# A change to a kernel

A Trainium2 kernel in raw Bass. Each change is traced through the code before it is run; then its result is given, and at the end why.

## The inputs

From the reference program:

~~~python
kernel_name = 'mk_gnn_resnorm_d1_gnn_r8_0c3a28'
_drawn_inputs = setup_inputs
def setup_inputs(seed: int=0):
    np.random.seed(seed)
    _w = jnp.asarray
    def _rec_inputs():
        import jax
        import jax.numpy as jnp
        _gk = jax.random.key(seed)
        x = -0.000202 + 1 * jax.random.normal(jax.random.fold_in(_gk, 1), (12500, 128), jnp.float32)
        src = jax.random.randint(jax.random.fold_in(_gk, 2), (200000,), 0, 12500, jnp.int32)
        dst = jnp.minimum((12500 * jax.random.uniform(jax.random.fold_in(_gk, 3), (200000,)) ** 2.0).astype(jnp.int32), 99999)
        _o = jnp.argsort(dst, stable=True)
        src = src[_o]
        dst = dst[_o]
        edge_attr_128 = 7.68618e-05 + 1.00005 * jax.random.normal(jax.random.fold_in(_gk, 11), (200000, 128), jnp.float32)
        return (x, src, dst, edge_attr_128)
    x, src, dst, edge_attr_128 = _rec_inputs()
    def _L0_gnn_setup():
        import jax, jax.numpy as jnp
        import numpy as np
        HIDDEN = 128
        HEADS = 8
        HEAD_DIM = HIDDEN // HEADS
        N_NODES = 6250
        N_EDGES = 62500
        key = jax.random.key(seed)
        ks = jax.random.split(key, 12)
        s = 1.0 / np.sqrt(HIDDEN)
        inp = {'edge_state': jax.random.normal(ks[0], (N_NODES, HIDDEN), jnp.float32), 'lg_edge_index': jax.random.randint(ks[1], (2, N_EDGES), 0, N_NODES, jnp.int64), 'angle_emb': jax.random.normal(ks[2], (N_EDGES, HIDDEN), jnp.float32), 'Wq': jax.random.normal(ks[3], (HIDDEN, HIDDEN), jnp.float32) * s, 'bq': jnp.zeros((HIDDEN,), jnp.float32), 'Wk': jax.random.normal(ks[4], (HIDDEN, HIDDEN), jnp.float32) * s, 'bk': jnp.zeros((HIDDEN,), jnp.float32), 'Wv': jax.random.normal(ks[5], (HIDDEN, HIDDEN), jnp.float32) * s, 'bv': jnp.zeros((HIDDEN,), jnp.float32), 'We': jax.random.normal(ks[6], (HIDDEN, HIDDEN), jnp.float32) * s, 'Wskip': jax.random.normal(ks[7], (HIDDEN, HIDDEN), jnp.float32) * s, 'bskip': jnp.zeros((HIDDEN,), jnp.float32), 'Wbeta': jax.random.normal(ks[8], (3 * HIDDEN, 1), jnp.float32) * s, 'ln_gamma': jnp.ones((HIDDEN,), jnp.float32), 'ln_beta': jnp.zeros((HIDDEN,), jnp.float32)}
        return inp
    _L0_gnn_all = _L0_gnn_setup()
    _L0_gnn_in = {k: v for k, v in _L0_gnn_all.items() if k in ('Wq', 'bq', 'Wk', 'bk', 'Wv', 'bv', 'We', 'Wskip', 'bskip', 'Wbeta', 'ln_gamma', 'ln_beta')}
    del _L0_gnn_all
    return {'x': x, 'src': src, 'dst': dst, 'edge_attr_128': edge_attr_128, 'L0_gnn_Wq': _L0_gnn_in['Wq'], 'L0_gnn_bq': _L0_gnn_in['bq'], 'L0_gnn_Wk': _L0_gnn_in['Wk'], 'L0_gnn_bk': _L0_gnn_in['bk'], 'L0_gnn_Wv': _L0_gnn_in['Wv'], 'L0_gnn_bv': _L0_gnn_in['bv'], 'L0_gnn_We': _L0_gnn_in['We'], 'L0_gnn_Wskip': _L0_gnn_in['Wskip'], 'L0_gnn_bskip': _L0_gnn_in['bskip'], 'L0_gnn_Wbeta': _L0_gnn_in['Wbeta'], 'L0_gnn_ln_gamma': _L0_gnn_in['ln_gamma'], 'L0_gnn_ln_beta': _L0_gnn_in['ln_beta']}
def setup_inputs(seed=0):
    import zlib
    import numpy as np
    out = dict(_drawn_inputs(seed))
    spreads = {'L0_gnn_bq': (0.0, 0.386),
     'L0_gnn_bk': (0.0, 0.8),
     'L0_gnn_bv': (0.0, 0.1),
     'L0_gnn_bskip': (0.0, 0.1),
     'L0_gnn_ln_gamma': (1.0, 0.2),
     'L0_gnn_ln_beta': (0.0, 0.1)}
    factors = {}
    for name, (base, spread) in spreads.items():
        noise = np.random.default_rng([zlib.crc32(name.encode()), seed]).standard_normal(out[name].shape)
        drawn = base * np.exp(spread * noise) if base else spread * noise
        out[name] = jnp.asarray(drawn.astype(out[name].dtype))
    for name, factor in factors.items():
        out[name] = (out[name] * factor).astype(out[name].dtype)
    return out
~~~

## The kernel

This version passes the check below. Parts that the changes do not touch are left out, as marked.

~~~python
import math
from contextlib import ExitStack
import concourse.bass as bass
from concourse import mybir
F32 = mybir.dt.float32
BF16 = mybir.dt.bfloat16
I32 = mybir.dt.int32
ALU = mybir.AluOpType
ACT = mybir.ActivationFunctionType
AX_X = mybir.AxisListType.X
RMAX = bass.bass_isa.ReduceOp.max
P = 128
H = 8
D = 16
C = H * D
N_NODES = 12500
N_EDGES = 200000
TILES_G = 4
EDGES_G = TILES_G * P
TILES_Q = 2 * TILES_G
PAIRS = 2 * -(-N_EDGES // (4 * EDGES_G))
GROUPS = 2 * PAIRS
TILES = GROUPS * TILES_G
EDGES = TILES * P
BLOCKS = 99
ROWS = BLOCKS * P
# ... lines 27 to 29 left out
FP = PAIRS // 2
FK = GROUPS // FP
# ... lines 32 to 83 left out
def build(nc, xT, x, eaT, srcT, dstT, dst, edgeT, w, out):
    ctx = ExitStack()
    with ctx:
        def sb(name, shape, dt=F32):
            return ctx.enter_context(nc.sbuf_tensor(name, shape, dt))
        def ps(name, shape):
            return ctx.enter_context(nc.psum_tensor(name, shape, F32))
        def sem(name):
            return ctx.enter_context(nc.semaphore(name))
        kv_tab = nc.dram_tensor("kv_tab", (ROWS, 2 * C), F32).ap()
# ... lines 94 to 105 left out
        wt = wt_ps[:, 0:2 * TILES_Q * H].rearrange("p (a t h) -> p a t h", a=4, t=TILES_G)
# ... lines 107 to 116 left out
        gamma = sb("gamma", [P, 1])
        beta_ln = sb("beta_ln", [P, 1])
        ident = sb("ident", [P, P])
        ones_f = sb("ones_f", [1, P])
        iota_n = sb("iota_n", [P, P])
        iota_pn = sb("iota_pn", [P, P])
        part_id = sb("part_id", [P, 1])
        zeros = sb("zeros", [P, ZERO_W])
        xt_buf = sb("xt_buf", [P, TSLOTS, TB * P])
        tab_buf = sb("tab_buf", [P, TSLOTS, TB, 2 * C])
        bq_row = sb("bq_row", [1, C])
        src_all = sb("src_all", [P, TILES], I32)
        dst_all = sb("dst_all", [P, TILES], I32)
        neg_rel = sb("neg_rel", [P, TILES])
        first = sb("first", [1, GROUPS])
        first_b = sb("first_b", [P, GROUPS])
        rel_rows = sb("rel_rows", [PAIRS // 2, 2 * PAIR], BF16)
        bad = sb("bad", [P, 4])
        bad_all = sb("bad_all", [P, 1])
        flag = sb("flag", [P, 1], I32)
        lows = sb("lows", [P, PAIRS])
# ... lines 138 to 143 stand in the diff
        hot_ne = sb("hot_ne", [P, 4, EDGES_G])
        dist_en = sb("dist_en", [P, 2, TILES_G, P], BF16)
        hot_en = sb("hot_en", [P, 4, TILES_G, P])
        kve = sb("kve", [P, 4, TILES_G, 2, C])
        prod = sb("prod", [P, 2, EDGES_G])
        logit = sb("logit", [P, TILES * H])
        top = sb("top", [P, 2])
        neg_pair = sb("neg_pair", [1, 1])
        neg_max = sb("neg_max", [1, 2])
        used_b = sb("used_b", [P, PAIRS])
        neg_end = sb("neg_end", [P, 1])
        wv = sb("wv", [P, 4, TILES_G, AC])
        sums = sb("sums", [P, 4, AC])
        ends = sb("ends", [P, 2])
        edge_i = sb("edge_i", [FP, 4, FK], I32)
        edge_f = sb("edge_f", [FP, 4, FK])
        highs = sb("highs", [FP, FK])
        gaps = sb("gaps", [FP, 3, FK])
        unit_end = sb("unit_end", [FP, 1])
        again = sb("again", [FP, FK])
        put_i = sb("put_i", [FP, FK], I32)
        pair_id = sb("pair_id", [FP, PAIRS])
        own = sb("own", [FP, 2, PAIRS])
        own_junk = sb("own_junk", [FP, 2, PAIRS])
        alike = sb("alike", [FP, FK, GROUPS])
        lower = sb("lower", [FP, FK, GROUPS])
        negs = sb("negs", [FP, 2 + FK])
        scales = sb("scales", [FP, 2 + FK])
        firsts = prod[0:FP, :, :].rearrange("p s e -> p (s e)")[:, 0:FK * AC].rearrange("p (k c) -> p k c", k=FK)
        base = kv[0:FP, 0, :, :].rearrange("p t c -> p (t c)")[:, 0:FK * AC].rearrange("p (k c) -> p k c", k=FK)
        g_kve = kve[:, 2, 0, :, :]
        g_kv = kv[:, 0, 0, :]
        g_q = kv[:, 0, 1, 0:C]
# ... lines 177 to 183 left out
        g_own = kve[:, 0, :, :, :].rearrange("p t a c -> p (t a) c")
        g_peers = kve[:, 1, :, :, :].rearrange("p t a c -> p (t a) c")
# ... lines 186 to 188 left out
        g_low = kve[:, 3, :, :, :].rearrange("p t a c -> p (t a c)")[:, 0:BLOCKS * H]
# ... lines 190 to 232 left out
        spot_x = kv[0:FP, 1, :, :].rearrange("p t c -> p (t c)")[:, 0:FK * C].rearrange("p (k c) -> p k c", k=FK)
        h_sum = wv[:, 0, 0, :]
        h_xt = ea[:, 0, 0:P]
        h_xr = kv[:, 0, 0, 0:CG]
        h_mix = kv[:, 1, 0, 0:C]
        h_bent = kv[:, 2, 0, 0:P]
        h_row = kv[:, 3, 0, 0:C]
        h_junk = kv[:, 0, 1, 0:C]
        h_rz = kv[:, 0, 2, 0:H]
        h_gate = kv[:, 1, 2, 0:8]
        h_bn = kv[:, 2, 2, 0:6]
        h_mv = kv[:, 3, 2, 0:2]
        h_var = kv[:, 3, 3, 0:4]
# ... lines 246 to 250 left out
        zeros_ok = sem("zeros_ok")
        ident_ok = sem("ident_ok")
        row_cast = sem("row_cast")
        gate_ok = sem("gate_ok")
        bq_ok = sem("bq_ok")
        w_ok = sem("w_ok")
        xt_ld = [sem(f"xt_ld{s}") for s in range(TSLOTS)]
        tab_mm = sem("tab_mm")
        tab_ev = sem("tab_ev")
        tab_st = [sem(f"tab_st{s}") for s in range(TSLOTS)]
        zero_st = sem("zero_st")
        setup = sem("setup")
        first_mm = sem("first_mm")
        rel_st = sem("rel_st")
        bad_ok = sem("bad_ok")
        flag_ok = sem("flag_ok")
        low_ok = sem("low_ok")
        lows_ok = sem("lows_ok")
        wide_steps = sem("wide_steps")
        spread_ok = sem("spread_ok")
        wide_ok = sem("wide_ok")
        ea_ld = [sem(f"ea_ld{p}") for p in range(2)]
# ... lines 273 to 278 stand in the diff
        maxb_ok = sem("maxb_ok")
        sum_ok = sem("sum_ok")
        hotne_ok = sem("hotne_ok")
        disten_ok = sem("disten_ok")
        negm_ok = sem("negm_ok")
        exp_ok = sem("exp_ok")
        denom_ok = sem("denom_ok")
        rowid_ok = sem("rowid_ok")
        sums_ok = sem("sums_ok")
        kve_ok = sem("kve_ok")
        prod_ok = sem("prod_ok")
        logit_ok = sem("logit_ok")
        top_ok = sem("top_ok")
        negp_ok = sem("negp_ok")
        max_ok = sem("max_ok")
# ... lines 294 to 306 stand in the diff
        firsts_ld = sem("firsts_ld")
        firsts_ok = sem("firsts_ok")
        base_ld = sem("base_ld")
        fix_mm = sem("fix_mm")
        fix_ok = sem("fix_ok")
        fix_st = sem("fix_st")
        sums_st = sem("sums_st")
        rows_ld = [sem(f"rows_ld{p}") for p in range(2)]
        rows_out = [sem(f"rows_out{p}") for p in range(4)]
        spot_ld = sem("spot_ld")
        spot_mm = sem("spot_mm")
        spot_ev = sem("spot_ev")
        spot_out = sem("spot_out")
        xr_mm = sem("xr_mm")
        turn_mm = sem("turn_mm")
        back_mm = sem("back_mm")
        xr_ev = sem("xr_ev")
        gexp_ok = sem("gexp_ok")
        keep_ok = sem("keep_ok")
        unit_ok = sem("unit_ok")
        bend_ok = sem("bend_ok")
        row_ev = sem("row_ev")
# ... lines 329 to 360 left out
        g_get = [sem(f"g_get{k}") for k in range(4)]
        g_go = sem("g_go")
        g_pe = sem("g_pe")
        g_dve = sem("g_dve")
        g_act = sem("g_act")
        store_free = sem("store_free")
        wskip_ok = sem("wskip_ok")
        stats_in = sem("stats_in")
        block = ctx.enter_context(nc.Block())
        kv_rows = kv_tab.rearrange("(r p b) c -> p r (b c)", p=P, b=TB)
        ahead_rows = q_tab[0:Q_AHEAD * UW, :].rearrange("(r p b) c -> p r (b c)", p=P, b=TB)
        sum_rows = sum_tab.rearrange("(b p) c -> p b c", p=P)
        out_rows = out.rearrange("(b p) c -> p b c", p=P)
        dst_line = dst.rearrange("(one e) -> one e", one=1)
        later_rows = sum_tab[1:ROWS, :]
        sum_zero = sum_tab.rearrange("(p j) c -> p (j c)", p=P)
        rounds = PAIRS // ROUND
        tab_banks = [e_ps[0], e_ps[1], q_ps[0], q_ps[1], sum_ps[0], sum_ps[1]]
        G_OWN, G_EXP, G_WV, G_DVE = 4, 18, 20, 23
        H_DVE, H_ACT, H_PE = 14, 10, 3
        at, ready = plan()
        build = query_plan()
# ... lines 383 to 388 stand in the diff
            return at[stage].get(t, [])
        def height(u):
            return P if u < UNITS else FP
        def q_blocks(r):
            return min(2, BLOCKS - 2 * r)
        def q_rows(r):
            b = q_blocks(r)
            return q_tab[r * UW:r * UW + b * P, :].rearrange("(p b) c -> p b c", b=b)
        def unit_sums(u):
            return u_sum[:, u % 4, :, :] if u < UNITS else base[:, 2 * (u - UNITS):2 * (u - UNITS) + 2, :]
        xr_to = sum_ps[0][:, AC:AC + 2 * CG].rearrange("p (k c) -> p k c", k=2)
        turn_to = sum_ps[1][:, AC:AC + UW].rearrange("p (k c) -> p k c", k=2)
        spot_to = e_ps[0][:, 0:FK * FP].rearrange("p (k c) -> p k c", k=FK)
        late_to = e_ps[1][:, 0:UW].rearrange("p (k c) -> p k c", k=2)
        back_step = {u: t for t, us in at["back"].items() for u in us}
        def back_to(u):
            return late_to if back_step[u] >= PAIRS + 2 else turn_to
        @block.sync
        def _(sp):
            for k, name in enumerate(("Wk", "Wv", "Wq")):
                sp.dma_start(w_kvq[:, k * C:(k + 1) * C], w[name]).then_inc(kvq_ld, 16)
            for k, name in enumerate(("bk", "bv", "bq")):
# ... lines 411 to 442 left out
                if r >= Q_AHEAD + 4:
                    sp.wait_ge(qrow_mm, r - Q_AHEAD - 3)
                n = q_blocks(r) * P
                sp.dma_start(xq[:, r % 4, 0:n], xT[:, r * UW:r * UW + n]).then_inc(xq_ld[r % 4], 16)
            def store_queries(r):
                sp.wait_ge(qrow_ev, r - Q_AHEAD + 1)
                sp.dma_start(q_rows(r), q_made[:, r % 4, 0:q_blocks(r), :]).then_inc(qrow_st[r % 4], 16)
            def queries_landed(r):
                sp.wait_ge(qrow_st[r % 4], 16 * len(range(r, Q_AHEAD - 1, -4)))
            def window(g):
                return sp.value_load(dst_all[0:1, g * TILES_G:g * TILES_G + 1], min_val=0, max_val=N_NODES)
            def load_edges(q):
                if q >= 2:
                    sp.wait_ge(e_ok, 2 * q - 2)
                sp.dma_start(ea[:, q % 2, :], eaT[:, q * PAIR:(q + 1) * PAIR]).then_inc(ea_ld[q % 2], 16)
            def load_row(q):
                if q >= 2:
                    sp.wait_ge(hotne_ok, 2 * q - 2)
                sp.dma_start(row_b[:, q % 2, :], rel_row[:, q * PAIR:(q + 1) * PAIR].to_broadcast([P, PAIR])
                             ).then_inc(row_ld[q % 2], 16)
            def load_queries(q):
# ... lines 464 to 470 stand in the diff
            def store(g):
                w0 = window(g)
                if g:
                    sp.wait_ge(sums_st, 16 * g)
                else:
                    sp.wait_ge(zero_st, 32)
                sp.sem_inc(store_free, 1)
                sp.wait_ge(sums_ok, g + 1)
                sp.dma_start(later_rows[bass.ds(w0, KEPT), :], sums[1:1 + KEPT, g % 4, :]).then_inc(sums_st, 16)
            def store_first(q):
                par = q % 2
                sp.dma_start(first_tab[2 * q:2 * q + 2, :].rearrange("(one u) c -> one u c", one=1),
                             sums[0:1, 2 * par:2 * par + 2, :]).then_inc(rows_st[par], 16)
            def load_firsts():
                for p in range(2):
                    sp.wait_ge(rows_st[p], 16 * (PAIRS // 2))
                sp.dma_start(firsts[:, :, :], first_tab.rearrange("(p k) c -> p k c", k=FK)).then_inc(firsts_ld, 16)
            def load_unit(u):
                sp.wait_ge(sums_st, 16 * ready[u])
                if u >= 4:
                    sp.wait_ge(mix_ok, u - 3)
# ... lines 492 to 513 left out
            with sp.If(grouped):
# ... lines 515 to 547 left out
                sp.wait_ge(spot_out, 16 * FK)
# ... lines 549 to 563 left out
            with sp.If(general):
# ... lines 565 to 568 left out
                def tile_load(t):
                    sp.dma_start(g_ea, eaT[:, bass.ds(t * P, P)]).then_inc(g_ld, 16)
                    sp.dma_start(g_dst, dst_line[:, bass.ds(t * P, P)].to_broadcast([P, P])).then_inc(g_ld, 16)
# ... lines 572 to 579 left out
                with sp.Fori(0, OUT_BLOCKS) as b:
# ... lines 581 to 583 left out
                    sp.sem_inc(store_free, 1)
                    sp.dma_start(out[bass.ds(b * P, P), :], h_row).then_inc(h_st, 16)
                    sp.wait_ge(h_st, 16 * b + 16)
                    sp.sem_inc(store_free, 1)
        @block.gpsimd
        def _(pool):
            pool.memset(zeros[:, :], 0.0).then_inc(zeros_ok, 1)
            pool.iota(iota_pn[:, :], [[-1, P]], base=0, channel_multiplier=1,
                      allow_small_or_imprecise_dtypes=True).then_inc(iota_ok, 1)
            pool.iota(iota_n[:, :], [[1, P]], base=0, channel_multiplier=0,
                      allow_small_or_imprecise_dtypes=True).then_inc(iota_ok, 1)
            pool.iota(part_id[:, :], [[0, 1]], base=0, channel_multiplier=1,
                      allow_small_or_imprecise_dtypes=True).then_inc(iota_ok, 1)
            pool.iota(pair_id[:, :], [[1, PAIRS]], base=0, channel_multiplier=-2,
                      allow_small_or_imprecise_dtypes=True).then_inc(iota_ok, 1)
            pool.wait_ge(setup, 9)
            pool.partition_all_reduce(bad_all[:, :], bad[:, 3:4], P, RMAX).then_inc(bad_ok, 1)
            pool.wait_ge(flag_ok, 1)
            grouped = pool.value_load(flag[0:1, 0:1], min_val=0, max_val=1)
            for r in range(TSLOTS):
                pool.wait_ge(tab_st[r], 16 * len(range(r, TAB_ROUNDS, TSLOTS)))
            def gather(q):
                par = q % 2
                for u in range(2):
# ... lines 608 to 621 stand in the diff
                    gather(q)
                pool.wait_ge(kve_ok, kve_count(GROUPS - 3))
                for k in range(FK):
                    pool.indirect_dma_start(
                        out=spot_x[:, k, :], out_offset=None, in_=x[:, :],
                        in_offset=bass.IndirectOffsetOnAxis(ap=edge_i[:, 0, k:k + 1], axis=0),
                    ).then_inc(spot_ld, 16)
                pool.wait_ge(sums_st, 16 * GROUPS)
                for k in range(FK):
                    pool.indirect_dma_start(
                        out=base[:, k, :], out_offset=None, in_=sum_tab[:, :],
                        in_offset=bass.IndirectOffsetOnAxis(ap=edge_i[:, 0, k:k + 1], axis=0),
                    ).then_inc(base_ld, 16)
            pool.wait_ge(wide_steps, 2)
            pool.partition_all_reduce(spread[:, 2:4], spread[:, 0:2], P, RMAX).then_inc(spread_ok, 1)
            with pool.If(grouped):
                pool.wait_ge(put_ok, 1)
                for p in range(4):
                    pool.wait_ge(rows_out[p], 16 * ((UNITS + 3 - p) // 4))
                for k in range(FK):
                    u = UNITS + k // 2
                    if k % 2 == 0:
                        pool.wait_ge(norm_ok, u + 1)
                    pool.indirect_dma_start(
                        out=out[:, :], out_offset=bass.IndirectOffsetOnAxis(ap=put_i[:, k:k + 1], axis=0),
                        in_=u_row[0:FP, u % 4, k % 2, :], in_offset=None, bounds_check=OUT_BLOCKS * P - 1, oob_is_err=False,
# ... lines 648 to 650 left out
            with pool.If(general):
                def tile_rows(t):
                    pool.sem_inc(g_go, 1)
# ... lines 654 to 656 left out
                    pool.sem_inc(g_go, 1)
                    for k, (to, table, col) in enumerate(((g_kv, kv_tab, 0), (g_q, q_tab, 1), (g_old, sum_tab, 1),
                                                          (g_old_max[:, :], max_tab, 1))):
                        pool.indirect_dma_start(
                            out=to, out_offset=None, in_=table[:, :],
# ... lines 662 to 664 left out
                    pool.sem_inc(g_go, 1)
                    for k, (table, of) in enumerate(((sum_tab, g_new), (max_tab, g_max[:, :]))):
                        pool.indirect_dma_start(
                            out=table[:, :], out_offset=bass.IndirectOffsetOnAxis(ap=g_put[:, :], axis=0),
# ... lines 669 to 681 left out
        def _(pe):
# ... lines 683 to 704 left out
            def edge_part(q, par, u, i, first_use):
# ... lines 706 to 708 left out
                if not first_use:
                    pe.wait_ge(kve_ok, kve_count(g - 2))
                for t in range(TILES_G):
                    mm = pe.matmul(e_ps[u][:, t * P:(t + 1) * P],
                                   ea[:, par, (u * TILES_G + t) * P:(u * TILES_G + t + 1) * P], we[:, :],
                                   start=True, stop=True)
                mm.then_inc(e_ok, 1)
            def q_spread(q, par, u, i, first_use):
# ... lines 717 to 722 left out
                for t in range(TILES_G):
# ... lines 724 to 776 left out
            def turn_back(u, t):
# ... lines 778 to 780 left out
                if back_step[u] >= PAIRS + 2:
                    pe.wait_ge(kve_ok, kve_count(GROUPS - 1))
# ... lines 783 to 788 left out
            def node_sums(q, par, u, first_use=False):
# ... lines 790 to 816 left out
                for t in range(TILES_G):
                    mm = pe.matmul(sum_ps[u][:, 0:AC], hot_en[:, s, t, :], wv[:, s, t, :], start=(t == 0),
                                   stop=(t == TILES_G - 1))
# ... lines 820 to 834 left out
            with pe.If(grouped):
# ... lines 836 to 857 left out
                def fix_sums():
                    pe.wait_ge(mask_ok, 2 * FK + 2)
                    pe.wait_ge(prod_ok, GROUPS)
                    pe.wait_ge(firsts_ok, 2)
                    for k in range(FK):
                        for m in range(FK):
                            mm = pe.matmul(q_ps[k // 2][0:FP, (k % 2) * AC:(k % 2 + 1) * AC], alike[:, m, k:GROUPS:FK],
                                           firsts[:, m, :], start=(m == 0), stop=(m == FK - 1))
                        mm.then_inc(fix_mm, 1)
                def spot_turn():
                    pe.wait_ge(spot_ld, 16 * FK)
                    pe.wait_ge(kve_ok, kve_count(GROUPS - 1))
                    for k in range(FK):
                        mm = pe.transpose(spot_to[:, k, :], spot_x[:, k, :], ident[0:FP, 0:FP])
# ... lines 872 to 911 left out
        def _(act):
# ... lines 913 to 918 left out
            def edge_distance(q, u, first_use=False):
# ... lines 920 to 922 left out
                for t in range(TILES_G):
                    last = act.activation(dist_en[:, u, t, :], iota_n[:, :], ACT.Abs,
                                          bias=neg_rel[:, bass.ds(g * TILES_G + t, 1)])
# ... lines 926 to 1033 left out
            def spot_out_of_bank():
                act.wait_ge(spot_mm, 1)
                for v in range(2):
                    u = UNITS + v
                    act.wait_ge(back_mm, u - 7)
                    act.copy(u_xt[:, u % 8, :, 0:FP], spot_to[:, 2 * v:2 * v + 2, :]).then_inc(spot_ev, 1)
            def step(q, par, i, first=None):
# ... lines 1041 to 1051 left out
                if first == 0:
                    act.wait_ge(maxb_ok, 1)
                    act.copy(used_b[:, 0:LAG + 1], neg_ps.to_broadcast([P, LAG + 1])).then_inc(negm_ok, 1)
                weights(q, par, q - LAG + 1 if first is None else 1, first is None or first >= 2)
                edge_one_hot(q, par, 1, first is None or first >= 2)
            with act.If(grouped):
# ... lines 1058 to 1064 left out
                def end_scales():
# ... lines 1066 to 1069 left out
                    act.activation(scales[:, :], negs[:, :], ACT.Exp, scale=-1.0, bias=neg_end[0:FP, :]
# ... lines 1071 to 1116 left out
        def _(dve):
# ... lines 1118 to 1120 left out
            dve.tensor_scalar(ident[:, :], iota_pn[:, :], 0.0, None, ALU.is_equal).then_inc(ident_ok, 1)
# ... lines 1122 to 1125 left out
            def table_rows(r):
                if r >= TSLOTS:
                    dve.wait_ge(tab_st[r % TSLOTS], 16 * (r // TSLOTS))
                for b in range(TB):
                    bank = tab_banks[r % 2 * TB + b]
                    dve.wait_ge(tab_mm, r * TB + b + 1)
                    if r < Q_ROUNDS:
                        dve.tensor_tensor(q_ahead[:, r, b, :], bank[:, 2 * C:3 * C], b_kvq[:, 2 * C:3 * C], ALU.add)
                    dve.tensor_tensor(tab_buf[:, r % TSLOTS, b, :], bank[:, 0:2 * C], b_kvq[:, 0:2 * C], ALU.add
# ... lines 1135 to 1138 left out
            dve.tensor_copy(first[:, :], dst_all[0:1, 0:TILES:TILES_G]).then_inc(setup, 1)
# ... lines 1140 to 1148 left out
            dve.tensor_tensor(rel_rows[:, :].rearrange("p (g e) -> p g e", e=EDGES_G), rows4,
                              rows4[:, :, 0:1].to_broadcast([PAIRS // 2, 4, EDGES_G]),
                              ALU.subtract).then_inc(row_cast, 1)
            for r in range(6, 9):
                table_rows(r)
            rel3 = neg_rel[:, :].rearrange("p (g t) -> p g t", t=TILES_G)
            dve.tensor_tensor(rel3, first_b[:, :].unsqueeze(2).to_broadcast([P, GROUPS, TILES_G]), rel3,
                              ALU.subtract).then_inc(setup, 1)
            dve.memset(bad[:, 2:3], -1.0).then_inc(setup, 1)
            table_rows(9)
            dve.tensor_reduce(highs[:, :], dst_rows_f.rearrange("p (g e) -> p g e", e=EDGES_G), AX_X, ALU.max
                              ).then_inc(setup, 1)
            dve.wait_ge(edge_ld, 16)
            dve.tensor_copy(edge_f[:, :, :], edge_i[:, :, :]).then_inc(gap_ok, 1)
            dve.wait_ge(iota_ok, 4)
            dve.tensor_scalar(unit_end[:, :], part_id[0:FP, :], float(UW), float(UW - 1), ALU.mult, ALU.add).then_inc(gap_ok, 1)
            table_rows(10)
            table_rows(11)
            dve.wait_ge(setup, 7)
            dve.tensor_reduce(bad[:, 0:1], neg_rel[:, :], AX_X, ALU.max).then_inc(low_ok, 1)
            dve.wait_ge(gap_ok, 2)
            dve.tensor_tensor(gaps[:, 2, :], unit_end[:, :].to_broadcast([FP, FK]), edge_f[:, 3, :], ALU.subtract
                              ).then_inc(gap_ok, 1)
# ... lines 1172 to 1183 stand in the diff
            dve.tensor_reduce(bad[:, 1:2], neg_rel[:, :], AX_X, ALU.min, negate=True).then_inc(low_ok, 1)
            dve.wait_ge(low_ok, 3)
            dve.tensor_scalar(bad[:, 1:2], bad[:, 1:2], float(-KEPT), None, ALU.add).then_inc(setup, 1)
            dve.wait_ge(setup, 8)
            dve.tensor_reduce(bad[:, 3:4], bad[:, 0:3], AX_X, ALU.max).then_inc(setup, 1)
            for r in range(15, TAB_ROUNDS):
                table_rows(r)
            dve.memset(eps_b[:, :], EPS).then_inc(eps_ok, 1)
            dve.wait_ge(w_ld, 16 * W_DMAS)
            dve.tensor_tensor(w_out[:, :], wbeta[:, 0, :], wbeta[:, 2, :], ALU.add).then_inc(gate_ok, 1)
            dve.tensor_tensor(w_skip[:, :], wbeta[:, 2, :], wbeta[:, 1, :], ALU.subtract).then_inc(gate_ok, 1)
            dve.wait_ge(gate_ok, 2)
            dve.tensor_tensor_reduce(skip_junk[:, :], wskip[:, 0:C], w_skip[:, :], 1.0, 0.0, ALU.mult, ALU.add,
                                     wskip[:, C:CG]).then_inc(wskip_ok, 1)
            dve.tensor_copy(skip_row[:, 0:C], bskip[0:1, :])
            dve.wait_ge(wskip_ok, 1)
            dve.tensor_tensor_reduce(skip_junk[0:1, :], bskip[0:1, :], w_skip[0:1, :], 1.0, 0.0, ALU.mult, ALU.add,
                                     skip_row[:, C:CG]).then_inc(wskip_ok, 1)
            dve.tensor_copy(bq_row[:, :], b_kvq[0:1, 2 * C:3 * C]).then_inc(bqrow_ok, 1)
            dve.wait_ge(ident_ok, 1)
            dve.tensor_scalar(ident2, ident[:, :], 2.0, None, ALU.mult).then_inc(ident2_ok, 1)
            dve.wait_ge(bad_ok, 1)
            dve.tensor_scalar(flag[:, :], bad_all[:, :], 0.0, None, ALU.is_le).then_inc(flag_ok, 1)
            dve.wait_ge(flag_ok, 1)
            grouped = dve.value_load(flag[0:1, 0:1], min_val=0, max_val=1)
# ... lines 1209 to 1222 stand in the diff
                dve.wait_ge(q_ok, g + 1)
                dve.wait_ge(kve_ok, kve_count(g))
                if not (first_use and par == 0):
                    dve.wait_ge(logit_ok, g - 1)
                dve.tensor_tensor(prod[:, u, :].rearrange("p (t c) -> p t c", c=C),
                                  q_ps[u][:, :].rearrange("p (t c) -> p t c", c=C),
                                  kve[:, s, :, 0, :], ALU.mult).then_inc(prod_ok, 1)
            def logits(q, par, u):
                g = 2 * q + u
                dve.wait_ge(prod_ok, g + 1)
                if q >= ROUND:
                    dve.wait_ge(denom_ok, q - ROUND + 1)
                dve.tensor_reduce(ring[:, q % ROUND, u * (TILES_G * H):(u + 1) * (TILES_G * H)],
                                  prod[:, u, :].rearrange("p (h d) -> p h d", d=D), AX_X, ALU.add).then_inc(logit_ok, 1)
            def pair_top(q, par, reuse=True):
                dve.wait_ge(logit_ok, 2 * q + 2)
                if reuse:
                    dve.wait_ge(topT_ok, q - 1)
                dve.tensor_reduce(top[:, par:par + 1], ring[:, q % ROUND, :], AX_X,
                                  ALU.max).then_inc(top_ok, 1)
                dve.tensor_reduce(lows[:, bass.ds(q, 1)], ring[:, q % ROUND, :], AX_X,
# ... lines 1244 to 1253 left out
            def weighted(q, par, u, reuse):
# ... lines 1255 to 1259 left out
                dve.tensor_tensor(wv[:, s, :, 0:C].rearrange("p t (h d) -> p t h d", d=D),
                                  kve[:, s, :, 1, :].rearrange("p t (h d) -> p t h d", d=D),
                                  wt[:, s, :, :].unsqueeze(3).to_broadcast([P, TILES_G, H, D]),
                                  ALU.mult).then_inc(wv_ok, 1)
            def node_one_hot(q, par, u, i, reuse=True):
# ... lines 1265 to 1269 left out
                dve.tensor_tensor(hot_ne[:, 2 * par + u, :], row_b[:, par, u * EDGES_G:(u + 1) * EDGES_G],
                                  row_id.to_broadcast([P, EDGES_G]), ALU.is_equal).then_inc(hotne_ok, 1)
            def attention(u):
# ... lines 1273 to 1276 left out
                else:
                    dve.wait_ge(fix_ok, FK)
# ... lines 1279 to 1283 left out
                dve.tensor_tensor(by_head, by_head, u_rz[0:m, u % 8, :, :].unsqueeze(3).to_broadcast([m, 2, H, D]),
# ... lines 1285 to 1288 left out
                for k in range(2):
                    last = dve.tensor_tensor_reduce(u_junk[0:m, k, :], rows[0:m, k, 0:C], w_out[0:m, :], 1.0, 0.0, ALU.mult,
                                                    ALU.add, u_gate[0:m, 0, u % 8, k:k + 1])
                last.then_inc(score_ok, 1)
            def gate(u):
                m = height(u)
                dve.wait_ge(gexp_ok, u + 1)
                dve.tensor_scalar(u_gate[0:m, 2, u % 8, :], u_gate[0:m, 1, u % 8, :], 1.0, None, ALU.add).then_inc(gden_ok, 1)
# ... lines 1297 to 1299 left out
                dve.tensor_scalar(u_gate[0:m, 4, u % 8, :], u_gate[0:m, 3, u % 8, :], -1.0, 1.0, ALU.mult, ALU.add
# ... lines 1301 to 1317 left out
            def mix(u):
# ... lines 1319 to 1322 left out
                for k in range(2):
                    last = dve.scalar_tensor_tensor(u_mix[0:m, u % 3, k, :], u_xr[0:m, u % 3, k, 0:C],
                                                    u_gate[0:m, 3, u % 8, k:k + 1], unit_sums(u)[0:m, k, 0:C],
                                                    ALU.mult, ALU.add)
# ... lines 1327 to 1364 left out
            with dve.If(grouped):
                dve.tensor_copy(row_id, part_id[:, :]).then_inc(rowid_ok, 1)
                dve.wait_ge(rowid_ok, 1)
                for k in range(FK):
                    dve.tensor_scalar(alike[:, k, :], first_b[0:FP, :], edge_f[:, 0, k:k + 1], None, ALU.is_equal
                                      ).then_inc(mask_ok, 1)
                    dve.tensor_scalar(lower[:, k, :], first_b[0:FP, :], edge_f[:, 0, k:k + 1], BIG, ALU.is_ge,
                                      ALU.mult).then_inc(mask_ok, 1)
                for c in range(2):
                    dve.tensor_scalar(own[:, c, :], pair_id[:, :], float(c), None, ALU.is_equal).then_inc(mask_ok, 1)
                for q in range(2):
                    for u in range(2):
                        node_one_hot(q, q, u, 0, False)
                for q in range(ROUND):
                    step(q, q % 2, q // 2, q)
                for i in range(1, rounds - 1):
                    for k in range(ROUND):
                        step(ROUND * i + k, k % 2, (ROUND // 2) * i + k // 2)
                for q in range(PAIRS - ROUND, PAIRS):
                    step(q, q % 2, q // 2, ahead=q + 2 < PAIRS)
                pair_max(PAIRS - 2, 0, PAIRS - LAG)
                pair_max(PAIRS - 1, 1, PAIRS - LAG)
                def own_scales():
                    dve.wait_ge(mask_ok, 2 * FK + 2)
# ... lines 1389 to 1399 stand in the diff
                def scale_firsts():
                    dve.wait_ge(scales_ok, 1)
                    dve.wait_ge(firsts_ld, 16)
                    for c in range(2):
                        dve.tensor_scalar(firsts[:, 2 * c:2 * c + 2, :], firsts[:, 2 * c:2 * c + 2, :], scales[:, c:c + 1],
                                          None, ALU.mult).then_inc(firsts_ok, 1)
                    dve.wait_ge(end_ok, 1)
                    dve.tensor_scalar(spread[:, 0:1], neg_end[:, :], -1.0, None, ALU.mult).then_inc(wide_steps, 1)
                def fix_base():
                    dve.wait_ge(base_ld, 16 * FK)
                    for k in range(FK):
                        dve.wait_ge(fix_mm, k + 1 if k % 2 else k + 2)
                        dve.scalar_tensor_tensor(base[:, k, :], base[:, k, :], scales[:, 2 + k:3 + k],
                                                 q_ps[k // 2][0:FP, (k % 2) * AC:(k % 2 + 1) * AC], ALU.mult, ALU.add
                                                 ).then_inc(fix_ok, 1)
                for t in range(PAIRS, STEPS):
                    if t == PAIRS + 1:
                        own_scales()
                    if t == SPOT_STEP - 1:
                        scale_firsts()
                    if t == SPOT_STEP:
                        fix_base()
# ... lines 1422 to 1425 left out
            dve.tensor_tensor(spread[:, 0:1], spread[:, 2:3], spread[:, 3:4], ALU.add).then_inc(wide_steps, 1)
            dve.wait_ge(wide_steps, 3)
            dve.tensor_scalar(wide[:, :], spread[:, 0:1], RANGE, 0.0, ALU.is_le, ALU.is_equal).then_inc(wide_ok, 1)
            dve.wait_ge(wide_ok, 1)
            general = dve.value_load(wide[0:1, 0:1], min_val=0, max_val=1)
            def general_tile(t):
# ... lines 1432 to 1440 left out
                link(dve.tensor_tensor(g_kve, g_kv.rearrange("p (a c) -> p a c", a=2),
                                       e_ps[0][:, 0:C].unsqueeze(1).to_broadcast([P, 2, C]), ALU.add))
                link(dve.tensor_tensor(g_prod, g_kve[:, 0, :], g_q, ALU.mult))
                link(dve.tensor_reduce(g_logit[:, :], g_prod.rearrange("p (h d) -> p h d", d=D), AX_X, ALU.add))
                link(dve.tensor_copy(g_own, g_logit[:, :].unsqueeze(2).to_broadcast([P, H, P])))
# ... lines 1446 to 1448 left out
                link(dve.tensor_scalar(g_same, g_dst_f, g_node[:, 0:1], None, ALU.is_equal))
                link(dve.tensor_scalar(g_apart, g_same, -1.0, BIG, ALU.add, ALU.mult))
                link(dve.scalar_tensor_tensor(g_before, iota_pn[:, :], 0.0, g_same, ALU.is_gt, ALU.mult))
                link(dve.tensor_reduce(g_node[:, 1:2], g_before, AX_X, ALU.max))
                link(dve.tensor_scalar(g_put[:, :], g_node[:, 1:2], float(ROWS), g_node[:, 0:1], ALU.mult, ALU.add))
                dve.wait_ge(g_pe, 3 * t + 2)
                link(dve.tensor_tensor(g_peers[:, 0:4, :], q_ps[0][:, :].rearrange("p (h e) -> p h e", e=P),
                                       g_same.unsqueeze(1).to_broadcast([P, 4, P]), ALU.mult))
                link(dve.tensor_tensor(g_peers[:, 4:H, :], q_ps[1][:, :].rearrange("p (h e) -> p h e", e=P),
                                       g_same.unsqueeze(1).to_broadcast([P, 4, P]), ALU.mult))
                link(dve.tensor_tensor(g_peers, g_peers, g_apart.unsqueeze(1).to_broadcast([P, H, P]), ALU.add))
# ... lines 1460 to 1466 left out
                link(dve.tensor_tensor(g_wv[:, 0:C].rearrange("p (h d) -> p h d", d=D),
                                       g_kve[:, 1, :].rearrange("p (h d) -> p h d", d=D),
                                       g_exp[:, 0, :].unsqueeze(2).to_broadcast([P, H, D]), ALU.mult))
                assert done[0] == G_WV
                link(dve.tensor_tensor(g_old[:, 0:C].rearrange("p (h d) -> p h d", d=D),
                                       g_old[:, 0:C].rearrange("p (h d) -> p h d", d=D),
                                       g_exp[:, 1, :].unsqueeze(2).to_broadcast([P, H, D]), ALU.mult))
                link(dve.tensor_tensor(g_old[:, C:AC], g_old[:, C:AC], g_exp[:, 1, :], ALU.mult))
                dve.wait_ge(g_pe, 3 * t + 3)
                link(dve.tensor_tensor(g_new, sum_ps[0][:, 0:AC], g_old, ALU.add))
                assert done[0] == G_DVE
            with dve.If(general):
# ... lines 1479 to 1481 left out
                with dve.Fori(0, OUT_BLOCKS) as b:
# ... lines 1483 to 1489 left out
                    tied(dve.tensor_tensor(by_head, by_head, h_rz.unsqueeze(2).to_broadcast([P, H, D]), ALU.mult), 3)
                    tied(dve.tensor_tensor_reduce(h_junk, h_sum[:, 0:C], w_out[:, :], 1.0, 0.0, ALU.mult, ALU.add,
                                                  h_gate[:, 0:1]), 4)
                    dve.wait_ge(h_act, H_ACT * b + 2)
                    tied(dve.tensor_scalar(h_gate[:, 2:3], h_gate[:, 1:2], 1.0, None, ALU.add), 5)
                    tied(dve.reciprocal(h_gate[:, 3:4], h_gate[:, 2:3]), 6)
                    tied(dve.tensor_scalar(h_gate[:, 4:5], h_gate[:, 3:4], -1.0, 1.0, ALU.mult, ALU.add), 7)
                    dve.wait_ge(h_act, H_ACT * b + 3)
                    tied(dve.scalar_tensor_tensor(h_mix, h_xr[:, 0:C], h_gate[:, 3:4], h_sum[:, 0:C], ALU.mult, ALU.add), 8)
                    tied(dve.bn_stats(h_bn, h_mix), 9)
                    dve.sem_inc(stats_in, 1)
# ... lines 1501 to 1505 left out
                    dve.sem_inc(stats_in, 1)
# ... lines 1507 to 1510 left out
def kernel(**inputs):
# ... lines 1512 to 1524 left out
    for u, groups in enumerate(plan()[1]):
        if groups < GROUPS:
            stored[u * FK] = first[groups]
    edges = np.stack([first, np.append(first[1:], 2 * ROWS), np.append(-1, first[:-1]), stored]).astype(np.int32)
    arrays = {
# ... lines 1530 to 1532 left out
        "dst": dst, "edgeT": np.ascontiguousarray(edges.reshape(4, FP, FK).transpose(1, 0, 2)),
# ... lines 1534 to 1545 left out
~~~

## The check

Each version is built for the chip and then run in the instruction-level simulator with its race detector on. The run must end, and the outputs must be finite and agree with the reference within bounds. A version can fail by a data race, a semaphore race, a deadlock, NaN or inf, wrong values, a read of memory that it has not written, or a refusal by the build. The simulator fills memory that was never written with NaN and refuses most reads of bytes that still belong to an earlier tile.

## Change 1, to the kernel above

~~~diff
--- before.py
+++ after.py
@@ -138,6 +138,7 @@
         spread = sb("spread", [P, 4])
         wide = sb("wide", [P, 1], I32)
         kv = sb("kv", [P, 4, TILES_G, 2 * C])
+        kv_spare = sb("kv_spare", [P, 2 * C])
         ea = sb("ea", [P, 2, 2 * EDGES_G])
         row_b = sb("row_b", [P, 2, 2 * EDGES_G], BF16)
         q_win = sb("q_win", [P, 4, C])
@@ -273,6 +274,7 @@
         row_ld = [sem(f"row_ld{p}") for p in range(2)]
         qw_ld = [sem(f"qw_ld{p}") for p in range(2)]
         kv_ld = [sem(f"kv_ld{s}") for s in range(4)]
+        head_ld = [sem(f"head_ld{k}") for k in range(3)]
         e_ok = sem("e_ok")
         q_ok = sem("q_ok")
         topT_ok = sem("topT_ok")
@@ -294,13 +296,10 @@
         hoten_ok = sem("hoten_ok")
         wv_ok = sem("wv_ok")
         rows_st = [sem(f"rows_st{p}") for p in range(2)]
-        load_free = sem("load_free")
         edge_ld = sem("edge_ld")
         gap_ok = sem("gap_ok")
-        again_ok = sem("again_ok")
         put_ok = sem("put_ok")
         mask_ok = sem("mask_ok")
-        lower_ok = sem("lower_ok")
         end_ok = sem("end_ok")
         negs_ok = sem("negs_ok")
         scales_ok = sem("scales_ok")
@@ -383,6 +382,8 @@
         SPOT_STEP = [t for t, us in at["xr"].items() if UNITS in us][0]
         def kve_head(q):
             return 3 * q + 1
+        def head_rows(q):
+            return kv_spare[:, :] if q % 3 == 2 else kv[:, 2 * (q % 3), 0, :]
         def kve_count(g):
             return 3 * (g // 2) + 2 + g % 2
         def due(stage, t):
@@ -464,7 +465,7 @@
                 nodes = [window(2 * q + u) for u in range(2)]
                 if q >= 2:
                     sp.wait_ge(q_ok, 2 * q - 2)
-                    sp.sem_inc(load_free, 1)
+                    sp.sem_inc(store_free, 1)
                 for u in range(2):
                     sp.dma_start(q_win[:, 2 * (q % 2) + u, :], q_tab[bass.ds(nodes[u], P), :]
                                  ).then_inc(qw_ld[q % 2], 16)
@@ -608,14 +609,16 @@
                     s = 2 * par + u
                     for t in range(TILES_G):
                         if q >= 2 and u == 0 and t == 0:
-                            pool.wait_ge(kve_ok, kve_head(q - 2))
+                            pool.wait_ge(e_ok, 2 * (q - 2) + 1)
+                            if q >= 3:
+                                pool.wait_ge(kve_ok, kve_head(q - 3))
                         elif q >= 2 and t == 1 - u:
                             pool.wait_ge(kve_ok, kve_count(2 * q + u - 4))
                         tile = (2 * q + u) * TILES_G + t
                         pool.indirect_dma_start(
-                            out=kv[:, s, t, :], out_offset=None, in_=kv_tab[:, :],
+                            out=head_rows(q) if u == t == 0 else kv[:, s, t, :], out_offset=None, in_=kv_tab[:, :],
                             in_offset=bass.IndirectOffsetOnAxis(ap=src_all[:, tile:tile + 1], axis=0),
-                        ).then_inc(kv_ld[s], 16)
+                        ).then_inc(head_ld[q % 3] if u == t == 0 else kv_ld[s], 16)
             with pool.If(grouped):
                 pool.wait_ge(ix_ld, 16)
                 for q in range(PAIRS):
@@ -1172,12 +1175,12 @@
             dve.tensor_tensor(gaps[:, 0, :], highs[:, :], edge_f[:, 1, :], ALU.subtract).then_inc(gap_ok, 1)
             dve.scalar_tensor_tensor(gaps[:, 1, :], edge_f[:, 0, :], float(-KEPT), edge_f[:, 2, :], ALU.add, ALU.subtract
                                      ).then_inc(gap_ok, 1)
-            dve.tensor_tensor(again[:, :], edge_f[:, 2, :], edge_f[:, 0, :], ALU.is_equal).then_inc(again_ok, 1)
+            dve.tensor_tensor(again[:, :], edge_f[:, 2, :], edge_f[:, 0, :], ALU.is_equal).then_inc(gap_ok, 1)
             table_rows(12)
             table_rows(13)
             dve.wait_ge(gap_ok, 5)
             dve.tensor_reduce(bad[0:FP, 2:3], gaps[:, :, :].rearrange("p a k -> p (a k)"), AX_X, ALU.max).then_inc(low_ok, 1)
-            dve.wait_ge(again_ok, 1)
+            dve.wait_ge(gap_ok, 6)
             dve.scalar_tensor_tensor(put_i[:, :], again[:, :], float(ROWS), edge_f[:, 0, :], ALU.mult, ALU.add
                                      ).then_inc(put_ok, 1)
             table_rows(14)
@@ -1209,14 +1212,23 @@
             def keys_values(q, par, u, i, reuse):
                 g = 2 * q + u
                 s = 2 * par + u
-                dve.wait_ge(kv_ld[s], 16 * TILES_G * (i + 1))
+                if u:
+                    dve.wait_ge(kv_ld[s], 16 * TILES_G * (i + 1))
+                else:
+                    dve.wait_ge(head_ld[q % 3], 16 * (q // 3 + 1))
                 dve.wait_ge(e_ok, g + 1)
                 if reuse:
                     dve.wait_ge(wv_ok, g - 3)
                 e4 = e_ps[u][:, :].rearrange("p (t c) -> p t c", c=C).unsqueeze(2)
-                for a, b in ((0, 1), (1, TILES_G)) if u == 0 else ((0, TILES_G),):
-                    dve.tensor_tensor(kve[:, s, a:b, :, :], kv[:, s, a:b, :].rearrange("p t (a c) -> p t a c", a=2),
-                                      e4[:, a:b, :, :].to_broadcast([P, b - a, 2, C]), ALU.add).then_inc(kve_ok, 1)
+                if u == 0:
+                    dve.tensor_tensor(kve[:, s, 0, :, :], head_rows(q).rearrange("p (a c) -> p a c", a=2),
+                                      e4[:, 0, :, :].to_broadcast([P, 2, C]), ALU.add).then_inc(kve_ok, 1)
+                a = 1 - u
+                if u == 0:
+                    dve.wait_ge(kv_ld[s], 16 * (TILES_G - 1) * (i + 1))
+                dve.tensor_tensor(kve[:, s, a:TILES_G, :, :],
+                                  kv[:, s, a:TILES_G, :].rearrange("p t (a c) -> p t a c", a=2),
+                                  e4[:, a:TILES_G, :, :].to_broadcast([P, TILES_G - a, 2, C]), ALU.add).then_inc(kve_ok, 1)
             def products(q, par, u, first_use):
                 g = 2 * q + u
                 s = 2 * par + u
@@ -1389,11 +1401,11 @@
                     dve.wait_ge(negm_ok, PAIRS - LAG)
                     by_pair = lower[:, :, :].rearrange("p k (j u) -> p k j u", u=2)
                     dve.tensor_tensor(by_pair, by_pair, used_b[0:FP, :].unsqueeze(1).unsqueeze(3).to_broadcast(
-                        [FP, FK, PAIRS, 2]), ALU.add).then_inc(lower_ok, 1)
+                        [FP, FK, PAIRS, 2]), ALU.add).then_inc(mask_ok, 1)
                     for c in range(2):
                         dve.tensor_tensor_reduce(own_junk[:, c, :], own[:, c, :], used_b[0:FP, :], 1.0, 0.0, ALU.mult,
                                                  ALU.add, negs[:, c:c + 1]).then_inc(negs_ok, 1)
-                    dve.wait_ge(lower_ok, 1)
+                    dve.wait_ge(mask_ok, 2 * FK + 3)
                     dve.tensor_reduce(negs[:, 2:2 + FK], lower[:, :, :], AX_X, ALU.min).then_inc(negs_ok, 1)
                     dve.wait_ge(lows_ok, PAIRS)
                     dve.tensor_reduce(spread[:, 1:2], lows[:, :], AX_X, ALU.max).then_inc(wide_steps, 1)
~~~

### Trace

1. The hunks in order.
 - A new SBUF tensor `kv_spare` [P, 256] F32.
 - Three new semaphores `head_ld0..2`.
 - `load_free`, `again_ok` and `lower_ok` are removed.
 - A helper `head_rows(q)` picks `kv[:, 0, 0, :]`, `kv[:, 2, 0, :]` or `kv_spare`.
 - `load_queries` now increments `store_free`.
 - `gather` changes the head tile's wait, destination and semaphore.
 - The `again` write counts on `gap_ok`, with a wait for 6.
 - `keys_values` waits for the head and the body separately and adds them in two instructions.
 - `own_scales` counts on `mask_ok`, with a wait for 11.

2. Sizes. N_EDGES / (4 * 512) = 97.66, so PAIRS = 196, GROUPS = 392, FP = 98 and FK = 4. `kv_spare` costs 256 * 4 = 1024 bytes per partition. The full SBUF total cannot be formed, because many allocations stand in omitted lines. Semaphores: three added and three removed, so the count is unchanged.

3. Is a head slot overwritten before it is read? Heads go q=0 to kv[0,0], q=1 to kv[2,0], q=2 to spare, q=3 to kv[0,0]. For q=3 the pool waits `kve_ok >= kve_head(0)` = 1. The DVE raises `kve_ok` in the order head, body, u=1, so 3 per pair, and the first count is the head add of pair 0. For q=100 (slot 1) the wait is kve_head(97) = 292 = 3*97+1, the head add of pair 97, and 97 % 3 = 1 is the same slot. For q=195 (slot 0) it is kve_head(192) = 577, and 192 % 3 = 0. The increment sits on the reading instruction itself, so the reuse is ordered. q=2 has no earlier reader of the spare.

4. Can a head write touch the body of another pair? Pair 4 puts its head in kv[2,0] while pair 3 (par 1) holds kv[2,1:4]. The body operand is `kv[:, s, a:TILES_G, :]` with `a = 1 - u` = 1 for u=0, so tile 0 of slots 0 and 2 is outside it. For u=1, a=0 with s = 1 or 3, which heads never use. The regions are disjoint.

5. The body reuse waits. At u=0, t=1 the branch `q >= 2 and t == 1 - u` waits `kve_count(2q - 4)` = 3(q-2)+2, the body add of pair q-2. At u=1, t=0 it waits kve_count(2q-3) = 3(q-2)+3. For q=2 these are 2 and 3. At u=1 the first branch is false, since it needs u == 0. Both cover the old readers.

6. Are the load counts right? For u=0, `kv_ld[s]` receives t=1,2,3, so 48 per pair, and the wait is 16 * 3 * (i+1). The old waits fix i as q // 2: q=0 needs 48, q=2 needs 96, q=195 needs 48*98 = 4704, which is all that arrives. For u=1 four tiles arrive and 64(i+1) is awaited. `head_ld[q % 3]` gets 16 per third pair, and the wait 16(q//3+1) gives 16 at q=2, 32 at q=3 and 16*66 at q=195, the 66th head in slot 0.

7. Could increments of a later DMA fill such a count? The Trainium skill's DMA page on completion increments warns that two DMAs in flight on one semaphore can do so. The head of q+3 is issued only after `kve_head(q)`, whose add follows the wait on `head_ld[q % 3]`. The body loads of q+2 are issued after kve_count(2q), whose add follows its own `kv_ld` wait. The three body DMAs of one pair share a semaphore, but the wait asks for their full sum. No foreign increment can stand in.

8. The new `pool.wait_ge(e_ok, 2 * (q - 2) + 1)`: can it close a cycle? For q=2 it needs the first edge product, which depends on `ea` loads and not on gather 2. For q=100 it needs e_ok 197, group 196 of the PE. That matmul waits `kve_count(194)` of pair 97, whose gathers were issued before gather 100. The old wait, kve_head(q-2), implied this one, since that add waits `e_ok >= g + 1`. The new wait is weaker, so no cycle appears. Each u=0 body load is issued after the head of its own pair, and the DVE awaits them in that same order.

9. Operands of the head add. `head_rows(q)` is [P, 256], rearranged to [P, 2, 128]. `e4[:, 0, :, :]` is [P, 1, 128], broadcast to [P, 2, 128]. The output is `kve[:, s, 0, :, :]`, [P, 2, 128]. One input is PSUM and the other SBUF, which VectorE allows. Body shapes are [P, 3, 2, 128]. The `wv_ok` wait still precedes the first write, and `e_ok >= g + 1` precedes both PSUM reads. The PE refills the bank only after `kve_count(g - 2)`, the final add of that group, so a bank meeting is not opened by the pause between the adds.

10. `q` must be a Python integer for `q % 3`. All printed callers unroll with `range`, and `step` gets `ROUND * i + k`. How the `step` body passes q is left out, but `2 * q + u` and `q % ROUND` are already used with it.

11. Late aliases. Pair 195's head now sits in kv[0,0], where formerly it was kv[2,0]. `base` shares slot 0, and its gathers wait `sums_st >= 16 * GROUPS`, which needs every group's sums, hence every kve add. `spot_x` is in slot 1 and is loaded after kve_count(389) = 3*194+3, the last par-0 u=1 reader; 512 of 1024 floats, away from any head. The g_ and h_ views belong to the later branch. Aliases in the omitted lines cannot be checked.

12. `gap_ok`: copy 1, unit_end 2, gaps 3, 4, 5, again 6. The waits for 2 and 5 keep their positions. Could the sixth increment meet the wait for 5 ahead of a gap write? All increments are on the VectorE, which the skill's TensorE page calls strict FIFO, so count 5 is gaps[1]. `put_i` reads `again` after 6. That closes the read-after-write that `again_ok` guarded.

13. `mask_ok`: 2*4 + 2 = 10 before `own_scales`, then the add to `lower` makes 11. The DVE waits 2*FK+3 = 11 before the min. The PE waits for 10 in `fix_sums`, reached by the `alike`, `lower` and `own` writes, and it reads `alike` and not `lower`. An extra count does no harm.

14. `store_free` replaces `load_free` in an SP increment. No printed line waits on either; a remaining use in the omitted lines cannot be seen. About 194 more counts are added to a counter of some hundreds, while `sums_st` already reaches 6272.

15. Weighing. The riskiest access is the head gather of pair q into a slot three pairs old. It is closed by `pool.wait_ge(kve_ok, kve_head(q - 3))`, and the arrival by `dve.wait_ge(head_ld[q % 3], 16 * (q // 3 + 1))`. What remains is 1 KiB of SBUF and unseen aliases. The forecast is a pass.

Verdict before the run: it passes the check (chance of passing: 88 in 100).

### Result

The version passed the check. It also gave the right result on a Trainium2 chip.

## Why change 1 passed

A near version failed with a semaphore race:

~~~text
SemaphoreRace: DVE (I-41712) waits for semaphore $138 kv_ld0 >= 64, which can be met by Pool (I-15432) (incremented it to 16), Pool (I-15435) (incremented it to 32), Pool (I-15438) (incremented it to 48), Pool (I-15441) (incremented it to 64) and also by Pool (I-15435) (incremented it to 32), Pool (I-15438) (incremented it to 48), Pool (I-15441) (incremented it to 64), Pool (I-15481) (incremented it to 80): on hardware the wait may pass after either.
~~~

From that version to this one (the hunks that bear on the fault; 4 others are left out):

~~~diff
--- before.py
+++ after.py
@@ -275,4 +275,5 @@
         qw_ld = [sem(f"qw_ld{p}") for p in range(2)]
         kv_ld = [sem(f"kv_ld{s}") for s in range(4)]
+        head_ld = [sem(f"head_ld{k}") for k in range(3)]
         e_ok = sem("e_ok")
         q_ok = sem("q_ok")
@@ -621,5 +619,5 @@
                             out=head_rows(q) if u == t == 0 else kv[:, s, t, :], out_offset=None, in_=kv_tab[:, :],
                             in_offset=bass.IndirectOffsetOnAxis(ap=src_all[:, tile:tile + 1], axis=0),
-                        ).then_inc(kv_ld[s], 16)
+                        ).then_inc(head_ld[q % 3] if u == t == 0 else kv_ld[s], 16)
             with pool.If(grouped):
                 pool.wait_ge(ix_ld, 16)
@@ -1215,5 +1213,8 @@
                 g = 2 * q + u
                 s = 2 * par + u
-                dve.wait_ge(kv_ld[s], 16 * TILES_G * (i + 1))
+                if u:
+                    dve.wait_ge(kv_ld[s], 16 * TILES_G * (i + 1))
+                else:
+                    dve.wait_ge(head_ld[q % 3], 16 * (q // 3 + 1))
                 dve.wait_ge(e_ok, g + 1)
                 if reuse:
@@ -1224,4 +1225,6 @@
                                       e4[:, 0, :, :].to_broadcast([P, 2, C]), ALU.add).then_inc(kve_ok, 1)
                 a = 1 - u
+                if u == 0:
+                    dve.wait_ge(kv_ld[s], 16 * (TILES_G - 1) * (i + 1))
                 dve.tensor_tensor(kve[:, s, a:TILES_G, :, :],
                                   kv[:, s, a:TILES_G, :].rearrange("p t (a c) -> p t a c", a=2),
~~~

The change lets the head gather of pair q start early. It waits for `e_ok` and, from q = 3, for `kve_head(q - 3)`, no longer for `kve_head(q - 2)`. Pair 2's head can therefore be in flight before the DVE has passed pair 0's load wait.

In the near version that head still counted on `kv_ld[s]`, and pair 0 waited for `kv_ld0 >= 64`. The message gives two ways to reach 64: Pool's first four increments, or the second to fourth plus I-15481. By issue order I-15432 is likely pair 0's head and I-15481 pair 2's. The wait could then pass with pair 0's head not landed.

The rule comes from the message: a wait must not be reachable by different increments. The DMA skill page gives the same hazard for two DMAs in flight on one semaphore.

Here `head_ld[q % 3]` carries only heads. The next head on the same semaphore, q + 3, is issued after `kve_head(q)`, and that add follows `dve.wait_ge(head_ld[q % 3], 16 * (q // 3 + 1))`. Slot reuse is closed by the same count. Body loads of pair q count 48 on `kv_ld[s]` for u = 0, and their successors, the body loads of pair q + 2, wait for `kve_count(2 * q)`. In the passing kernel before the change, the head's wait for `kve_head(q - 2)` protected the shared count.

The trace in hindsight. The forecast was right. Step 7 decided it: it asked whether a later DMA could fill a count and closed both semaphores by their reuse waits; steps 3 and 6 supplied the counts, and these recount correctly (577 for q = 195, 4704, 16*66). Steps 2, 10, 11 and 14 leaned on left-out lines: the SBUF total, the q passed by `step`, unseen aliases and other uses of the removed or reused semaphores. The pass shows that the build has the space and names it needs and that the checker found no alias conflict in this run.

To carry over. When one load of a group is allowed to start earlier than the others, check whether its increment can reach a semaphore whose earlier wait has not yet passed, without being ordered after the increments which that wait counts; if it can, the early load needs such an order, or a count of its own, with the next increment on that count ordered after its wait or after the increments the wait counts, or else that earlier wait must ask for the full sum of the increments that can reach it, the early load's included.
